# A change to a kernel

A Trainium2 kernel in Tile. Each change is traced through the code before it is run; then its result is given, and at the end why.

## The inputs

From the reference program:

~~~python
kernel_name = 'mk_cond_resid_d2_seqx_r4_52c477'
_drawn_inputs = setup_inputs
def setup_inputs(seed: int=0):
    np.random.seed(seed)
    _w = jnp.asarray
    def _rec_inputs():
        import jax
        import jax.numpy as jnp
        _rk = jax.random.key(seed)
        x = -0.000125 + 0.9999 * jax.random.normal(jax.random.fold_in(_rk, 1), (8, 256, 1024), jnp.float32)
        _lenS = 256 - jax.random.randint(jax.random.fold_in(_rk, 7), (8,), 0, max(1, 256 // 4) + 1, jnp.int32)
        _lenS2 = 256 - jax.random.randint(jax.random.fold_in(_rk, 8), (8,), 0, max(1, 256 // 4) + 1, jnp.int32)
        itok_B_0_7 = jax.random.randint(jax.random.fold_in(_rk, 11), (8,), 0, 8, jnp.int32)
        itok_B_0_15 = jax.random.randint(jax.random.fold_in(_rk, 12), (8,), 0, 16, jnp.int32)
        return (x, itok_B_0_7, itok_B_0_15)
    x, itok_B_0_7, itok_B_0_15 = _rec_inputs()
    def _L0_cond_setup():
        import jax, jax.numpy as jnp
        import numpy as np
        TOP_K = 2
        LANG_BIAS = 5.0
        SCALING = 32.0 / 16.0
        LANGUAGE_PAD_ID = -1
        key = jax.random.key(seed)
        ks = jax.random.split(key, 6)
        B, T, D, O, E, R = (4, 512, 1024, 1024, 8, 16)
        x = jax.random.normal(ks[0], (B, T, D), dtype=jnp.float32)
        language_ids = jax.random.randint(ks[1], (B,), 0, E).astype(jnp.int64)
        W = jax.random.normal(ks[2], (O, D), dtype=jnp.float32) * (1.0 / np.sqrt(D))
        Wr = jax.random.normal(ks[3], (E, D), dtype=jnp.float32) * (1.0 / np.sqrt(D))
        A = jax.random.normal(ks[4], (E, R, D), dtype=jnp.float32) * (1.0 / np.sqrt(D))
        Bm = jax.random.normal(ks[5], (O, R), dtype=jnp.float32) * 0.0
        Bm = jnp.broadcast_to(Bm, (E, O, R)) + jax.random.normal(ks[5], (E, O, R), dtype=jnp.float32) * 0.02
        return {'x': x, 'language_ids': language_ids, 'W': W, 'Wr': Wr, 'A': A, 'B': Bm}
    _L0_cond_all = _L0_cond_setup()
    _L0_cond_in = {k: v for k, v in _L0_cond_all.items() if k in ('W', 'Wr', 'A', 'B')}
    del _L0_cond_all
    def _L1_cond_setup():
        import jax, jax.numpy as jnp
        import numpy as np
        MAX_LORAS = 16
        IN, OUT = (1024, 1024)
        B, S = (8, 512)
        key = jax.random.key(seed)
        k1, k2, k3 = jax.random.split(key, 3)
        x = jax.random.normal(k1, (B, S, IN), dtype=jnp.float32)
        adapter_ids = jax.random.randint(k2, (B,), 0, MAX_LORAS)
        weight = jax.random.normal(k3, (MAX_LORAS, OUT, IN), dtype=jnp.float32) * 0.02
        return {'x': x, 'adapter_ids': adapter_ids, 'weight': weight}
    _L1_cond_all = _L1_cond_setup()
    _L1_cond_in = {k: v for k, v in _L1_cond_all.items() if k in ('weight',)}
    del _L1_cond_all
    return {'x': x, 'itok_B_0_7': itok_B_0_7, 'itok_B_0_15': itok_B_0_15, 'L0_cond_W': _L0_cond_in['W'], 'L0_cond_Wr': _L0_cond_in['Wr'], 'L0_cond_A': _L0_cond_in['A'], 'L0_cond_B': _L0_cond_in['B'], 'L1_cond_weight': _L1_cond_in['weight']}
def setup_inputs(seed=0):
    import zlib
    import numpy as np
    out = dict(_drawn_inputs(seed))
    spreads = {}
    factors = {'L0_cond_Wr': 4.977}
    for name, (base, spread) in spreads.items():
        noise = np.random.default_rng([zlib.crc32(name.encode()), seed]).standard_normal(out[name].shape)
        drawn = base * np.exp(spread * noise) if base else spread * noise
        out[name] = jnp.asarray(drawn.astype(out[name].dtype))
    for name, factor in factors.items():
        out[name] = (out[name] * factor).astype(out[name].dtype)
    return out
~~~

## The kernel

This version passes the check below.

~~~python
from contextlib import ExitStack
import concourse.bass as bass
import concourse.tile as tile
from concourse import mybir
from concourse.bass import ts
from concourse.masks import make_identity
from concourse._compat import with_exitstack
F32 = mybir.dt.float32
I32 = mybir.dt.int32
AF = mybir.ActivationFunctionType
ALU = mybir.AluOpType
AX = mybir.AxisListType
PSUM = bass.MemoryType.PSUM
P = 128
NE = 8
LANG_BIAS = 5.0
SCALING = 2.0
NEG = -3.0e38
WARM = 6
@with_exitstack
def kernel_body(
    ctx: ExitStack,
    tc: tile.TileContext,
    xT: bass.AP,
    lang: bass.AP,
    adapt: bass.AP,
    w11T: bass.AP,
    wT: bass.AP,
    awT: bass.AP,
    bT: bass.AP,
    w1: bass.AP,
    out: bass.AP,
):
    nc = tc.nc
    D = O = 1024
    E = NE
    ER = awT.shape[2] - E
    EA = ER + E
    R = ER // E
    NB = lang.shape[1]
    NAD = w1.shape[0]
    S = 256
    KC = D // P
    KH = KC // 2
    TH = NB * S // 2
    TQ = TH // 2
    OG = O // 2
    OQ = OG // 2
    C = TH // P
    CQ = C // 2
    SH = S // 2
    const = ctx.enter_context(tc.tile_pool(name="const", bufs=1))
    blocks = ctx.enter_context(tc.tile_pool(name="blocks", bufs=1))
    sub1 = ctx.enter_context(tc.tile_pool(name="sub1", bufs=1))
    sub2 = ctx.enter_context(tc.tile_pool(name="sub2", bufs=2))
    sub3 = ctx.enter_context(tc.tile_pool(name="sub3", bufs=1))
    psum = ctx.enter_context(tc.tile_pool(name="psum", bufs=1, space=PSUM))
    IJ = ("11", "12", "21", "22")
    xb = {ij: blocks.tile([P, KH, TH], F32, name=f"x{ij}") for ij in IJ}
    yb = {ij: blocks.tile([P, KH, TH], F32, name=f"y{ij}") for ij in IJ}
    wb = {ij: blocks.tile([P, KH, OG], F32, name=f"w{ij}") for ij in IJ}
    def flat(blk):
        return blk.rearrange("p k n -> p (k n)")
    def pair(name, n):
        return psum.tile([P, 2, TQ], F32, name=name, tag=f"pair{n}")
    def single(name, n):
        return psum.tile([P, TQ], F32, name=name, tag=f"single{n}")
    def halves(pair_):
        return [pair_[:, v, :] for v in range(2)]
    def singles(name):
        return [single(f"{name}{v}", v) for v in range(2)]
    role = [0, 1, 2]
    def roles(name):
        a, x, b = role
        role[:] = [x, b, a]
        return lambda which: pair(f"{which}_{name}", dict(A=a, X=x, B=b)[which])
    def yq(ij):
        return flat(yb[ij]).rearrange("p (q m n) -> p q m n", q=4, m=2)
    def xk(k, j, c):
        return xb[f"{k // KH + 1}{j+1}"][:, k % KH, c * TQ : (c + 1) * TQ]
    aw_sb = flat(yb["12"])[:, : KC * EA].rearrange("p (k e) -> p k e", k=KC)
    hT = [flat(yb["22"])[:, j * C * ER : (j + 1) * C * ER].rearrange("p (c e) -> p c e", c=C) for j in range(2)]
    QS = P // 4
    squares = [flat(yb["22"])[:, (2 + j) * C * ER : (3 + j) * C * ER] for j in range(2)]
    small = {}
    def rtile(shape, tag):
        if tag not in small:
            n = 1
            for s in shape[1:]:
                n *= s
            at = small.get(None, KC * EA)
            small[None] = at + n
            t = flat(yb["12"])[:, at : at + n]
            small[tag] = t if len(shape) == 2 else t.rearrange("p (c e) -> p c e", c=shape[1])
        return small[tag]
    b_sb = const.tile([ER, O], F32, name="b_sb")
    ids = const.tile([1, 2, NB], I32, name="ids")
    def load_x(queue, i, j, c, k0, k1):
        queue.dma_start(
            xb[f"{i+1}{j+1}"][:, k0:k1, c * TQ : (c + 1) * TQ], xT[i, j, c, k0:k1].rearrange("k p n -> p k n")
        )
    def load_w(i, j):
        nc.sync.dma_start(wb[f"{i+1}{j+1}"], wT[2 * i + j - 1])
    def load_w11(queue, h, k0, k1):
        queue.dma_start(
            wb["11"][:, k0:k1, h * OQ : (h + 1) * OQ], w11T[h, k0:k1].rearrange("k p n -> p k n")
        )
    def load_aw(queue, k0, k1):
        queue.dma_start(aw_sb[:, k0:k1, :], awT[k0:k1].rearrange("k p e -> p k e"))
    load_w11(nc.scalar, 0, 2, 3)
    load_x(nc.sync, 0, 0, 0, 2, 3)
    load_aw(nc.scalar, 2, 4)
    load_x(nc.sync, 0, 0, 0, 3, 4)
    load_w11(nc.scalar, 0, 3, 4)
    load_x(nc.sync, 0, 0, 0, 0, 1)
    load_w11(nc.scalar, 0, 0, 2)
    load_x(nc.sync, 0, 0, 0, 1, 2)
    load_aw(nc.scalar, 0, 2)
    load_w11(nc.sync, 1, 0, 4)
    load_x(nc.sync, 0, 0, 1, 0, 2)
    load_x(nc.sync, 0, 0, 1, 2, 4)
    load_aw(nc.sync, 4, 8)
    load_x(nc.sync, 1, 0, 0, 0, 4)
    load_x(nc.sync, 1, 0, 1, 0, 4)
    load_x(nc.sync, 0, 1, 0, 0, 4)
    load_x(nc.sync, 1, 1, 0, 0, 4)
    load_x(nc.sync, 0, 1, 1, 0, 4)
    load_x(nc.sync, 1, 1, 1, 0, 4)
    load_w(0, 1)
    nc.sync.dma_start(b_sb, bT)
    load_w(1, 1)
    load_w(1, 0)
    ident = const.tile([P, P], F32, name="ident")
    make_identity(nc, ident)
    desc_i = const.tile([P, E], I32, name="desc_i")
    nc.gpsimd.iota(desc_i, pattern=[[-1, E]], base=E, channel_multiplier=0)
    ecol_i = const.tile([P, E], I32, name="ecol_i")
    nc.gpsimd.iota(ecol_i, pattern=[[1, E]], base=0, channel_multiplier=0)
    desc = const.tile([P, E], F32, name="desc")
    nc.vector.tensor_copy(desc, desc_i)
    ecol = const.tile([P, E], F32, name="ecol")
    nc.vector.tensor_copy(ecol, ecol_i)
    nc.gpsimd.dma_start(ids[:, 0, :], lang)
    nc.gpsimd.dma_start(ids[:, 1, :], adapt)
    ids_f = const.tile([1, 2 * NB], F32, name="ids_f")
    bias = const.tile([P, NB, E], F32, name="bias")
    aid_i = const.tile([1, NB], I32, name="aid_i")
    ones = const.tile([1, P], F32, name="ones")
    nc.vector.memset(ones, 1.0)
    def use_ids(wide):
        nc.vector.tensor_tensor(
            bias,
            wide.unsqueeze(2).to_broadcast([P, NB, E]),
            ecol.unsqueeze(1).to_broadcast([P, NB, E]),
            ALU.is_equal,
        )
        nc.vector.tensor_scalar(bias, bias, LANG_BIAS, None, ALU.mult)
    def use_adapter_ids():
        nc.vector.tensor_copy(ids_f, ids.rearrange("o t b -> o (t b)"))
        wrap = const.tile([1, NB], F32, name="wrap")
        nc.vector.tensor_scalar(wrap, ids_f[:, NB:], 0.0, float(NAD), ALU.is_lt, ALU.mult)
        nc.vector.tensor_tensor(wrap, ids_f[:, NB:], wrap, ALU.add)
        nc.vector.tensor_scalar(aid_i, wrap, 0.0, float(NAD - 1), ALU.max, ALU.min)
    def copy(out_, x, scale=1.0):
        if scale == 1.0:
            nc.scalar.copy(out_, x)
        else:
            nc.scalar.activation(out_, x, AF.Copy, scale=scale)
    def tt(out_, x, y, op):
        nc.vector.tensor_tensor(out_, x, y, op)
    def add(out_, x, y):
        tt(out_, x, y, ALU.add)
    def minus(out_, x, y):
        tt(out_, x, y, ALU.subtract)
    def add_identity(blk, k0=0, k1=KH):
        d = bass.AP(blk.tensor, blk.offset + k0 * (OG + P), [blk.ap[0], [OG + P, k1 - k0], [1, P]])
        add(d, d, ident.unsqueeze(1).to_broadcast([P, k1 - k0, P]))
    hg = [const.tile([ER, 4, C, QS], F32, name=f"hg{j}") for j in range(2)]
    lg = [rtile([P, C, E], f"lg{j}") for j in range(2)]
    gate8 = {}
    projected = {}
    def project(j, c, banks=None, some=range(KC), first=True, last=True):
        if first:
            projected[j, c] = banks
        ps = projected[j, c]
        for k in some:
            for r in range(CQ):
                v, u = divmod(r, 2)
                nc.tensor.matmul(
                    ps[v][:, u * EA : (u + 1) * EA],
                    lhsT=xk(k, j, c)[:, ts(r, P)],
                    rhs=aw_sb[:, k, :],
                    start=(first and k == some[0] and u == 0),
                    stop=(last and k == some[-1]),
                    skip_group_check=True,
                )
    def take(j, c):
        ps = projected[j, c]
        b0 = (2 * j + c) * (CQ // 2)
        for v in range(2):
            two = slice(c * CQ + 2 * v, c * CQ + 2 * v + 2)
            h = ps[v][:, : 2 * EA].rearrange("p (u e) -> p u e", u=2)
            add(lg[j][:, two, :], h[:, :, ER:], bias[:, b0 + v, :].unsqueeze(1).to_broadcast([P, 2, E]))
            nc.scalar.copy(hT[j][:, two, :], h[:, :, :ER])
    def first_max(src, j, n):
        m = rtile([P, C], f"m{n}")
        place = rtile([P, C, E], f"place{n}")
        first = rtile([P, C], f"first{n}")
        hot = rtile([P, C, E], f"hot{n}")
        wide = [P, C, E]
        return m, hot, [
            lambda: nc.vector.tensor_reduce(m, src, AX.X, ALU.max),
            lambda: tt(place, src, m.unsqueeze(2).to_broadcast(wide), ALU.is_equal),
            lambda: tt(place, place, desc.unsqueeze(1).to_broadcast(wide), ALU.mult),
            lambda: nc.vector.tensor_reduce(first, place, AX.X, ALU.max),
            lambda: tt(hot, place, first.unsqueeze(2).to_broadcast(wide), ALU.is_equal),
        ]
    def gating(j):
        m1, hot1, ops1 = first_max(lg[j], j, 1)
        rest = rtile([P, C, E], "rest")
        m2, hot2, ops2 = first_max(rest, j, 2)
        dm = rtile([P, C], "dm")
        ex = rtile([P, C], "ex")
        den = rtile([P, C], "den")
        g1 = rtile([P, C], "g1")
        g2 = rtile([P, C], "g2")
        wide = [P, C, E]
        def onto_h():
            h = hT[j].rearrange("p c (e r) -> p (c e) r", r=R)
            g = hot1.rearrange("p c e -> p (c e)").unsqueeze(2).to_broadcast([P, C * E, R])
            tt(h, h, g, ALU.mult)
        ops = ops1 + [
            lambda: nc.vector.scalar_tensor_tensor(rest, hot1, NEG, lg[j], ALU.mult, ALU.add)
        ] + ops2 + [
            lambda: minus(dm, m2, m1),
            lambda: nc.scalar.activation(ex, dm, AF.Exp),
            lambda: nc.vector.tensor_scalar(den, ex, 1.0, None, ALU.add),
            lambda: nc.vector.reciprocal(g1, den),
            lambda: nc.vector.tensor_scalar(g1, g1, -SCALING if j else SCALING, None, ALU.mult),
            lambda: tt(g2, g1, ex, ALU.mult),
            lambda: tt(hot1, hot1, g1.unsqueeze(2).to_broadcast(wide), ALU.mult),
            lambda: tt(hot2, hot2, g2.unsqueeze(2).to_broadcast(wide), ALU.mult),
            lambda: add(hot1, hot1, hot2),
        ]
        return [(0.26, f) for f in ops] + [(us(2 * TQ), onto_h), (us(2 * TQ), lambda: turn(j))]
    def turn(j):
        nc.vector.transpose(squares[j], hT[j].rearrange("p n (b r) -> p b n r", b=4))
        v = squares[j].rearrange("p (b n) -> p b n", b=4)
        for a in range(4):
            for b in range(4):
                to = hg[j][b * QS : (b + 1) * QS, a].rearrange("p n q -> p (n q)")
                if a != b:
                    nc.sync.dma_start(to, v[a * QS : (a + 1) * QS, b])
                else:
                    nc.gpsimd.tensor_copy(to, v[a * QS : (a + 1) * QS, b])
    def turned(j, c):
        return hg[j][:, :, c * CQ : (c + 1) * CQ, :].rearrange("p a n q -> p n a q")
    bdiff = const.tile([ER, OG + 3 * OQ], F32, name="bdiff")
    def b_differences():
        minus(bdiff[:, :OG], b_sb[:, :OG], b_sb[:, OG:])
        for n, x in enumerate((b_sb[:, :OG], b_sb[:, OG:], bdiff[:, :OG])):
            minus(bdiff[:, OG + n * OQ : OG + (n + 1) * OQ], x[:, :OQ], x[:, OQ:])
    def b_part(rows):
        x = (b_sb[:, :OG], b_sb[:, OG:], bdiff[:, :OG])[rows]
        return x[:, :OQ], x[:, OQ:], bdiff[:, OG + rows * OQ : OG + (rows + 1) * OQ]
    now = {"pe": 0.0, "dve": 0.0}
    events = {}
    queue = []
    done = {}
    hold = [""]
    def us(n):
        return (n + 66) / 960
    def vec(t, fn, key=None):
        fn()
        now["dve"] += t
        done[key] = events[key] = now["dve"] + 0.1
    def event(name, later=0.0):
        events[name] = now["pe"] + later
    def free(q):
        return max((events[w] for w in q[1]), default=0.0) if all(w in events for w in q[1]) else None
    def ahead(until):
        while now["dve"] < until:
            may = [
                (t, i)
                for i, t in enumerate(map(free, queue))
                if t is not None and t < until and queue[i][2][0] in (hold[0] or queue[i][2][0])
            ]
            ready = [i for t, i in may if t <= now["dve"]]
            if ready:
                t, _, key, fn = queue.pop(ready[0])
                vec(t, fn, key)
            elif may:
                now["dve"] = min(may)[0]
            else:
                return
    def force(key):
        if key not in done:
            n = [q[2] for q in queue].index(key)
            for q in [q for q in queue[: n + 1] if free(q) is not None]:
                queue.remove(q)
                now["dve"] = max(now["dve"], free(q))
                vec(q[0], q[3], q[2])
        assert key in done, key
        now["pe"] = max(now["pe"], done[key] + 0.1)
    def after(t, fn, key=None):
        ahead(now["pe"])
        now["dve"] = max(now["dve"], now["pe"] + 0.2)
        vec(t, fn, key)
    def block_sums(fn, out_, x, y, n, what=(), name=None):
        w = KH // n
        cut = lambda t, c: t[:, c * w : (c + 1) * w, :]
        size = out_.shape[2] * w
        return [
            (us(size), what, f"{name}{c}", lambda c=c: fn(cut(out_, c), cut(x, c), cut(y, c))) for c in range(n)
        ]
    def w_sum(fn, out_, x, y, what=(), name=None):
        return block_sums(fn, wb[out_], wb[x], wb[y], 2, what, name)
    def negate_w(out_, x):
        for c in (0, 2):
            copy(wb[out_][:, c : c + 2], wb[x][:, c : c + 2], -1.0)
    def add_w(out_, x):
        for c in (0, 2):
            nc.gpsimd.dma_start(wb[out_][:, c : c + 2], wb[x][:, c : c + 2], accum_op=ALU.add)
    subs = {}
    NQ = TQ // 2
    spare = lambda at, n: flat(xb["11"])[:, at : at + n]
    def third(key, leaf, lhs, rhs, place, what):
        ra = lambda i, j: lhs()[:, j, ts(i, P)]
        rb = lambda i, j: rhs()[:, i, ts(j, NQ)]
        n0, n1 = slice(0, NQ), slice(NQ, TQ)
        t, own = {}, {}
        at = {"r13": 0, "r2": P, "r4": 2 * P, "q13": 3 * P, "q2": 3 * P + NQ, "q4": 3 * P + 2 * NQ}
        me = f"{key}:L{leaf}"
        def op(name, tag, fn, x, y, what):
            width = P if name[0] == "r" else NQ
            def run():
                if place == 0:
                    t[name] = sub3.tile([P, width], F32, name=f"{name}_{key}{leaf}", tag=tag)
                elif place == 3:
                    t[name] = flat(yb["12"])[:, 2048 + at[tag] : 2048 + at[tag] + width]
                else:
                    t[name] = spare(1536 + (place - 1) * 1152 + at[tag], width)
                fn(t[name], *(t[v] if isinstance(v, str) else v() for v in (x, y)))
            return us(width), what, f"{me}.{name}", run
        A, B = (lambda i, j: lambda: ra(i, j)), (lambda i, j: lambda: rb(i, j))
        ops = [
            op("r1", "r13", add, A(1, 0), A(1, 1), what),
            op("q1", "q13", minus, B(0, 1), B(0, 0), what),
            op("r2", "r2", minus, "r1", A(0, 0), what),
            op("q2", "q2", minus, B(1, 1), "q1", what),
            op("r4", "r4", minus, A(0, 1), "r2", what),
            op("q4", "q4", minus, B(1, 0), "q2", what),
        ]
        ops3 = [
            op("r3", "r13", minus, A(0, 0), A(1, 0), (f"{me}.5", f"{me}.r2")),
            op("q3", "q13", minus, B(1, 1), B(0, 1), (f"{me}.5", f"{me}.q2")),
        ]
        def piece(n, acc=None, banks=None, fresh=False):
            if n in (1, 5):
                own[n] = (single(f"P{n}_{key}{leaf}", n // 5) if banks is None else banks[n // 5])[:, n0]
            for x in {3: ("r4",), 4: ("q4",), 5: ("r1", "q1"), 6: ("r2", "q2", "P1"), 7: ("r3", "q3", "P6")}.get(n, ()):
                force(f"{me}.{x}")
            out_, l, r = {
                1: lambda: (own[1], ra(0, 0), rb(0, 0)),
                2: lambda: (acc[:, 0, n0], ra(0, 1), rb(1, 0)),
                3: lambda: (acc[:, 0, n1], t["r4"], rb(1, 1)),
                4: lambda: (acc[:, 1, n0], ra(1, 1), t["q4"]),
                5: lambda: (own[5], t["r1"], t["q1"]),
                6: lambda: (own[1], t["r2"], t["q2"]),
                7: lambda: (own[1], t["r3"], t["q3"]),
            }[n]()
            nc.tensor.matmul(out_, lhsT=l, rhs=r, start=(n in (1, 5) or fresh and n in (2, 4)), stop=True, skip_group_check=True)
            now["pe"] += 0.432
            event(f"{me}.{n}", 0.2)
        def take(n, dest, base=None, sub=False):
            cut = lambda v: {1: v[:, 0, n0], 6: v[:, 0, n1], 5: v[:, :, n1]}[n]
            if n == 7:
                cut = lambda v: v[:, 1, :].rearrange("p (j n) -> p j n", j=2)
            src = own[5 if n == 5 else 1]
            if n in (5, 7):
                src = src.unsqueeze(1).to_broadcast([P, 2, NQ])
            evict(NQ if n in (1, 6) else TQ, cut(dest), src, None if base is None else cut(base), f"{me}.P{n}", sub)
        return ops, ops3, piece, take
    def make_subs(key, w, x, leaves=(), what=(), last=(), place=0, early=False):
        before = (f"{last}:P7",) if last else ()
        leaf2 = what + ((f"{last}:L2.7",) if last else ())
        def a(i, j):
            return wb[w][:, 2 * j : 2 * j + 2, i * OQ : (i + 1) * OQ]
        def b(i, j):
            return xb[x][:, 2 * i : 2 * i + 2, j * TQ : (j + 1) * TQ]
        t = {}
        def op(name, fn, x, y, what):
            pool = sub2 if name[1] == "2" else sub1
            width = OQ if name[0] == "s" else TQ
            def run():
                if place and name[1] == "1":
                    at = 0 if name[0] == "s" else 512
                    t[name] = spare(at, 2 * width).rearrange("p (k n) -> p k n", k=2)
                else:
                    t[name] = pool.tile([P, 2, width], F32, name=f"{name}_{key}", tag=name)
                fn(t[name], *(t[v] if isinstance(v, str) else v for v in (x, y)))
            return us(2 * width), what, f"{key}.{name}", run
        late = [
            (us(2 * OQ), (f"{key}:P6",), f"{key}.s4", lambda: minus(t["s2"], a(0, 1), t["s2"])),
            (us(2 * TQ), (f"{key}:P6",), f"{key}.t4", lambda: minus(t["t2"], b(1, 0), t["t2"])),
        ]
        deep = {}
        if 2 in leaves:
            deep[2] = third(key, 2, lambda: a(0, 1), lambda: b(1, 0), 0, leaf2)
        if 3 in leaves:
            deep[3] = third(key, 3, lambda: t["s2"], lambda: b(1, 1), 1, (f"{key}:P6",))
        if 4 in leaves:
            deep[4] = third(key, 4, lambda: a(1, 1), lambda: t["t2"], 3 if early else 2, (f"{key}:P6",))
        subs[key] = (a, b, t, late, deep)
        return [
            op("s1", add, a(1, 0), a(1, 1), what),
            op("t1", minus, b(0, 1), b(0, 0), what),
            op("s2", minus, "s1", a(0, 0), what),
            op("t2", minus, b(1, 1), "t1", what),
        ] + (deep[2][0] if 2 in leaves else []) + [
            op("s3", minus, a(0, 0), a(1, 0), what + before),
            op("t3", minus, b(1, 1), b(0, 1), what + before),
        ]
    def evict(n, dest, acc, base=None, key=None, sub=False):
        if base is None:
            copy(dest, acc, -1.0 if sub else 1.0)
            done[key] = now["pe"] + us(n) + 0.2
        else:
            after(us(n), lambda: minus(dest, base, acc) if sub else add(dest, acc, base), key)
    def multiply(up=None, tokens=None):
        def mm(acc, lhs, rhs, first=False, rows=None, c=0, part=(0, 1), ms=(0, 1)):
            steps = [(lhs[:, k, ts(m, P)], rhs[:, k, :], m) for k in part for m in ms] if part else []
            if up is not None and rows is not None:
                steps += [(up[rows][:, ts(m, P)], turned(tokens, c), m) for m in ms]
            for i, (l, r, m) in enumerate(steps):
                nc.tensor.matmul(
                    acc[:, m, :],
                    lhsT=l,
                    rhs=r,
                    start=(first and i < len(ms)),
                    stop=(i >= len(steps) - len(ms)),
                    skip_group_check=True,
                )
                now["pe"] += 0.859
        return mm
    def opening(key, dest):
        idle = pair("idle", 2)
        for i in range(WARM):
            nc.tensor.matmul(idle[:, 0, :P], lhsT=ident, rhs=ident, start=True, stop=True)
        mm = multiply()
        ops = make_subs(key, "11", "11")
        sums_of = [ops[i][3] for i in range(6)]
        a, b, t, late, _ = subs.pop(key)
        X = pair(f"X_{key}", 0)
        A = pair(f"A_{key}", 1)
        add_identity(wb["11"], 0, 2)
        mm(X, a(0, 1), b(1, 0), True, part=(0,))
        project(0, 0, singles("ps_h_0_0"), (2,), last=False)
        mm(X, a(0, 1), b(1, 0), part=(1,))
        nc.scalar.copy(dest[:, 0], X)
        project(0, 0, None, (3,), False, False)
        mm(A, a(0, 0), b(0, 0), True, part=(0,))
        project(0, 0, None, (0,), False, False)
        mm(A, a(0, 0), b(0, 0), part=(1,))
        project(0, 0, None, (1,), False, False)
        use_adapter_ids()
        add_identity(wb["11"], 2, 4)
        for f in sums_of[:4]:
            f()
        q1, q2, q3 = (dest[:, q] for q in (1, 2, 3))
        ops, ops3, piece, out = third(key, 5, lambda: t["s1"], lambda: t["t1"], 0, ())
        for o in ops[:2]:
            vec(o[0], o[3], o[2])
        add(dest[:, 0], A, dest[:, 0])
        wide = pair("ids_wide", 2)[:, 0, :NB]
        nc.tensor.matmul(wide, lhsT=ones, rhs=ids_f[:, :NB], start=True, stop=True)
        use_ids(wide)
        own = halves(pair(f"P5_{key}", 0))
        B = pair(f"B_{key}", 2)
        def both(n):
            out(n, q3)
            out(n, q1)
        def add_B(q):
            for m, n in ((0, 2 * NQ), (1, NQ)):
                add(q[:, m, :n], B[:, m, :n], q[:, m, :n])
        piece(1, banks=own)
        piece(5, banks=own)
        both(1)
        mm(A, t["s2"], t["t2"])
        event(f"{key}:P6")
        for o in ops[2:]:
            vec(o[0], o[3], o[2])
        for f in sums_of[4:]:
            f()
        for o in ops3:
            vec(o[0], o[3], o[2])
        late[0][3]()
        next_leaf = third(key, 3, lambda: t["s2"], lambda: b(1, 1), 3, ())
        for o in next_leaf[0]:
            vec(o[0], o[3], o[2])
        late[1][3]()
        piece(6)
        both(6)
        for n in (2, 3, 4):
            piece(n, B, fresh=True)
        project(0, 0, None, (KH,), False, False)
        piece(7)
        both(7)
        add(q1, A, q1)
        for q in (q3, q1):
            out(5, q, q)
        add_B(q3)
        project(0, 0, None, range(KH + 1, KC), False)
        take(0, 0)
        ops, ops3, piece, out = next_leaf
        mm(A, t["s3"], t["t3"])
        add(dest[:, 3], A, dest[:, 3])
        quarter = halves(pair("ps_h_0_1", 0))
        chunk = lambda k: project(0, 1, quarter, (k,), k == 0, k == KC - 1)
        chunk(0)
        piece(1)
        out(1, q1, q1)
        piece(5)
        for o in ops3:
            vec(o[0], o[3], o[2])
        chunk(1)
        piece(6)
        out(6, q1, q1)
        next_leaf = third(key, 4, lambda: a(1, 1), lambda: t["t2"], 0, ())
        for o in next_leaf[0]:
            vec(o[0], o[3], o[2])
        chunk(2)
        for n in (2, 3, 4):
            piece(n, B)
        chunk(3)
        piece(7)
        out(7, q1, q1)
        last_out = out
        ops, ops3, piece, out = next_leaf
        last_out(5, q1, q1)
        add_B(q1)
        chunk(4)
        chunk(5)
        piece(1)
        out(1, q2)
        piece(5)
        for o in ops3:
            vec(o[0], o[3], o[2])
        chunk(6)
        piece(6)
        out(6, q2)
        for n in (2, 3, 4):
            piece(n, A)
        chunk(7)
        piece(7)
        out(7, q2)
        add_identity(wb["22"])
        negate_w("21", "21")
        b_differences()
        out(5, q2, q2)
        add(q2, A, q2)
    def product(key, base, dest, lora=None, tokens=None, sub=False, joined=None):
        a, b, t, late, deep = subs.pop(key)
        mm = multiply(dict(zip("01d", b_part(lora))) if lora is not None else None, tokens)
        new = roles(key)
        old = [base[:, q] if base is not None else None for q in range(4)]
        at = [dest[:, q] for q in range(4)]
        def need(*names):
            for n in names:
                force(f"{key}.{n}")
        def put(q, acc, more=False, name=None):
            evict(2 * TQ, at[q], acc, at[q] if more else old[q], f"{key}.{name}", sub)
        def join(q):
            if joined is not None:
                y, x = joined
                nc.gpsimd.dma_start(y[:, q], x[:, q], accum_op=ALU.add)
                events[f"{key}:join{q}"] = now["dve"] + 8.0
        own = list(deep[2][1]) if 2 in deep else []
        own += late[:1] + (deep[3][0] if 3 in deep else []) + late[1:] + (deep[4][0] if 4 in deep else [])
        own += (deep[3][1] if 3 in deep else []) + (deep[4][1] if 4 in deep else [])
        rest = list(queue)
        queue[:] = [q for q in rest if q[2].startswith(key)] + own + [q for q in rest if not q[2].startswith(key)]
        A = new("A")
        mm(A, a(0, 0), b(0, 0), True)
        X = new("X")
        nc.scalar.copy(X, A)
        if 2 in deep:
            _, _, piece, take = deep[2]
            B = new("B")
            if key == "2":
                need("s1", "t1")
                mm(B, t["s1"], t["t1"], True, ms=(0,))
            piece(1)
            take(1, at[0], old[0], sub)
            up_late = key in ("2", "5")
            if key != "2":
                need("s1", "t1")
                mm(B, t["s1"], t["t1"], True, None if up_late else "1", 1, ms=(0,))
            piece(5)
            need("s2", "t2")
            mm(A, t["s2"], t["t2"])
            event(f"{key}:P6", 0.2)
            put(1, A, name="A6")
            piece(6)
            take(6, at[0], old[0], sub)
            mm(B, t["s1"], t["t1"], True, "1", 1, ms=(1,))
            if up_late:
                mm(B, None, None, False, "1", 1, part=(), ms=(0,))
            put(3, B, name="B5")
            for n in (2, 3, 4):
                piece(n, X)
            mm(X, None, None, False, "0", 0, part=())
            piece(7)
            take(7, at[0], old[0], sub)
            take(5, at[0], at[0], sub)
            put(0, X, True, "X2")
        else:
            B = new("B")
            need("s1", "t1")
            mm(B, t["s1"], t["t1"], True, "1", 1)
            put(3, B, name="B5")
            need("s2", "t2")
            mm(A, t["s2"], t["t2"])
            event(f"{key}:P6", 0.2)
            put(1, A, name="A6")
            mm(X, a(0, 1), b(1, 0), False, "0", 0)
            put(0, X, name="X2")
        join(0)
        need("s3", "t3", "A6")
        mm(A, t["s3"], t["t3"])
        event(f"{key}:P7", 0.2)
        put(3, A, True, "A7")
        join(3)
        if 4 in deep:
            _, _, piece4, take4 = deep[4]
            piece4(1)
            take4(1, at[2], old[2], sub)
        if 3 in deep:
            hold[0] = key
            _, _, piece, take = deep[3]
            force(f"{key}.X2")
            piece(1, banks=halves(X))
            take(1, at[1], at[1], sub)
            force(f"{key}.B5")
            mm(B, None, None, False, "d", 1, part=())
            piece(5, banks=halves(X))
            if 4 in deep:
                piece4(5)
            piece(6)
            take(6, at[1], at[1], sub)
            if 4 in deep:
                piece4(6)
                take4(6, at[2], old[2], sub)
            for n in (2, 3, 4):
                piece(n, B)
            piece(7)
            take(7, at[1], at[1], sub)
            take(5, at[1], at[1], sub)
            if 4 in deep:
                force(f"{key}.A7")
                mm(A, None, None, False, "1", 0, part=())
        elif 4 in deep:
            need("s4", "B5")
            mm(B, t["s2"], b(1, 1), False, "d", 1, ms=(0,))
            piece4(5)
            mm(B, t["s2"], b(1, 1), False, "d", 1, ms=(1,))
            piece4(6)
            take4(6, at[2], old[2], sub)
        else:
            need("s4", "B5")
            mm(B, t["s2"], b(1, 1), False, "d", 1)
        put(1, B, True, "B3")
        join(1)
        if 4 in deep:
            if 3 not in deep:
                force(f"{key}.A7")
                mm(A, None, None, False, "1", 0, part=())
            for n in (2, 3, 4):
                piece4(n, A)
            piece4(7)
            take4(7, at[2], old[2], sub)
            take4(5, at[2], at[2], sub)
            put(2, A, True, "A4")
        else:
            need("t4", "A7")
            mm(A, a(1, 1), t["t2"], False, "1", 0)
            put(2, A, name="A4")
        join(2)
        hold[0] = ""
        ahead(now["pe"])
    todo = []
    def pump(place, last=7):
        share = sum(t[0] for t in todo) / (last - place + 1)
        i = 0
        while i < len(todo) and (share > 0.3 or place == last):
            if todo[i][1] > place:
                i += 1
                continue
            t, _, fn = todo.pop(i)
            fn()
            share -= t
    def pieces(fn, out_, x, y, n):
        return [(t, 0, f) for t, _, _, f in block_sums(fn, out_, x, y, n)]
    half_of = lambda ij, i: flat(xb[ij])[:, i * KH * OG : (i + 1) * KH * OG].rearrange(
        "p (k n) -> p k n", k=KH
    )
    rawset = [
        {"12": half_of("12", 0), "22": half_of("12", 1), "11": wb["12"], "21": wb["11"], "t": wb["21"]},
        {"12": half_of("21", 0), "11": half_of("21", 1), "22": half_of("22", 0), "21": half_of("22", 1), "t": wb["22"]},
    ]
    s_last = []
    syset = [
        [lambda i=i: spare(i * 512, 512) for i in range(3)] + [lambda: s_last[0]],
        [lambda i=i: spare(1536 + i * 512, 512) for i in range(4)],
    ]
    sums, adapter = {}, {}
    order = [b for b in range(NB // 2, NB)] + [b for b in range(NB // 2)]
    def load_w1(u, *which):
        if u >= NB:
            return
        if u not in adapter:
            b = order[u]
            adapter[u] = nc.sync.value_load(aid_i[0:1, b : b + 1], min_val=0, max_val=NAD - 1)
        for ij in which:
            i, g = int(ij[0]) - 1, int(ij[1]) - 1
            nc.sync.dma_start(
                rawset[u % 2][ij], w1[bass.ds(adapter[u], 1), g, i].rearrange("a p k n -> p (a k) n")
            )
    def prep_w1(u, first):
        v = rawset[u % 2]
        return (
            [(0.69, first, lambda: add_identity(v["11"])), (0.69, first, lambda: add_identity(v["22"]))]
            + [(t[0], first, t[2]) for t in pieces(minus, v["12"], v["12"], v["11"], 2)]
            + [(t[0], first, t[2]) for t in pieces(minus, v["t"], v["22"], v["12"], 2)]
        )
    def yhalf(b):
        j, r = divmod(b, NB // 2)
        c, s = divmod(r, 2)
        def half(i, k):
            v = yq(f"{k+1}{j+1}").rearrange("p (r c) m n -> p r c m n", c=2)[:, :, c]
            return v[:, :, :, s * S + i * SH : s * S + (i + 1) * SH]
        return half
    def prep_y(u):
        half = yhalf(order[u])
        if not s_last:
            s_last.append(sub1.tile([P, 512], F32, name="s_last", tag="s3"))
        sums[u] = [t().rearrange("p (r m n) -> p r m n", r=2, m=2) for t in syset[u % 2]]
        s1, s2, s3, s4 = sums[u]
        return [
            (0.69, 0, lambda: add(s1, half(1, 0), half(1, 1))),
            (0.69, 0, lambda: minus(s2, s1, half(0, 0))),
            (0.69, 0, lambda: minus(s3, half(0, 0), half(1, 0))),
            (0.69, 0, lambda: minus(s4, half(0, 1), s2)),
        ]
    def adapt(u):
        b = order[u]
        half = yhalf(b)
        s1, s2, s3, s4 = sums[u]
        w = rawset[u % 2]
        accs = {}
        new = roles(f"1_{u}")
        def mm(name, lhs, rhs, first=False):
            if first:
                accs[name] = new(name)[:, 0, :]
            for k in range(KH):
                nc.tensor.matmul(
                    accs[name],
                    lhsT=lhs[:, k // 2, k % 2, :],
                    rhs=rhs[:, k, :],
                    start=(first and k == 0),
                    stop=(k == KH - 1),
                    skip_group_check=True,
                )
            return accs[name]
        def store(i, o0=0, o1=O, queue=nc.sync):
            r = b * S + i * SH
            queue.dma_start(out[r : r + SH, o0:o1], z[i][:, o0:o1])
        z = [
            pool.tile([P, O], F32, name=f"z_{u}_{i}", tag=tag)
            for i, (pool, tag) in enumerate(((sub1, "t1"), (sub1, "t3")) if u % 2 else ((sub2, "t2"), (sub2, "t2")))
        ]
        c11, c12, c21, c22 = (z[i][:, ts(j, OG)] for i in range(2) for j in range(2))
        if u + 1 == NB:
            adapt_last(half, sums[u], w, z, mm, store)
            return
        neg = b >= NB // 2
        join = minus if neg else add
        def onto(dest, acc):
            join(dest, dest, acc)
        def first(dest, acc):
            copy(dest, acc, -1.0 if neg else 1.0)
        first(c11, mm("A", half(0, 0), w["11"], True))
        for t in pieces(minus, w["11"], w["t"], w["11"], 2):
            t[2]()
        pump(1)
        first(c22, mm("B", s1, w["12"], True))
        load_w1(u + 2, "12")
        pump(2)
        first(c12, mm("A", s2, w["t"]))
        for t in pieces(minus, w["t"], w["21"], w["t"], 2):
            t[2]()
        pump(3)
        onto(c11, mm("X", half(0, 1), w["21"], True))
        load_w1(u + 2, "21")
        pump(4)
        onto(c22, mm("A", s3, w["11"]))
        load_w1(u + 2, "11")
        pump(5)
        onto(c12, mm("B", s4, w["22"]))
        store(0)
        load_w1(u + 2, "22")
        pump(6)
        first(c21, mm("A", half(1, 1), w["t"]))
        store(1)
        pump(7)
    def adapt_last(half, sy, w, z, mm, store):
        s1, s2, s3, s4 = sy
        m = OG // 2
        accs = [t[:, :m] for t in singles("A_last")]
        c11, c12, c21, c22 = (z[i][:, ts(j, OG)] for i in range(2) for j in range(2))
        def in_two(lhs, rhs, first=False):
            for v, acc in enumerate(accs):
                for k in range(KH):
                    nc.tensor.matmul(
                        acc,
                        lhsT=lhs[:, k // 2, k % 2, :],
                        rhs=rhs[:, k, ts(v, m)],
                        start=(first and k == 0),
                        stop=(k == KH - 1),
                        skip_group_check=True,
                    )
                yield ts(v, m), acc
        for o, acc in in_two(half(0, 0), w["11"], True):
            copy(c11[:, o], acc)
        for t in pieces(minus, w["11"], w["t"], w["11"], 2):
            t[2]()
        copy(c22, mm("B", s1, w["12"], True))
        for o, acc in in_two(s2, w["t"]):
            copy(c12[:, o], acc)
        for t in pieces(minus, w["t"], w["21"], w["t"], 2):
            t[2]()
        add(c11, mm("X", half(0, 1), w["21"], True), c11)
        for o, acc in in_two(s3, w["11"]):
            add(c22[:, o], acc, c22[:, o])
        store(1, OG, O)
        add(c12, mm("B", s4, w["22"]), c12)
        store(0)
        ends = in_two(half(1, 1), w["t"])
        o, acc = next(ends)
        nc.vector.tensor_copy(c21[:, o], acc)
        store(1, 0, m)
        o, acc = next(ends)
        nc.scalar.copy(c21[:, o], acc)
        store(1, m, OG, nc.scalar)
    ctx.enter_context(tc.manual_schedule())
    y11, y12, y21, y22 = (yq(ij) for ij in IJ)
    def run(ops):
        for o in ops:
            vec(o[0], o[3], o[2])
    def add_x(out_, x, k0=0, k1=KH):
        nc.gpsimd.dma_start(xb[out_][:, k0:k1], xb[x][:, k0:k1], accum_op=ALU.add)
    def add_raw(out_, i, j):
        for c in range(2):
            nc.gpsimd.dma_start(
                xb[out_][:, :, c * TQ : (c + 1) * TQ], xT[i, j, c].rearrange("k p n -> p k n"), accum_op=ALU.add
            )
    def raw(out_, i, j):
        for c in range(2):
            nc.sync.dma_start(xb[out_][:, :, c * TQ : (c + 1) * TQ], xT[i, j, c].rearrange("k p n -> p k n"))
    opening("1", y21)
    add_w("21", "22")
    add_w("11", "21")
    done.clear()
    now["pe"], now["dve"] = 0.0, 6.0
    event("S2", 16.0)
    after(0.4, lambda: take(0, 1))
    for i, (t, f) in enumerate(gating(0)):
        vec(t, f, "gates0")
    project(1, 0, halves(pair("ps_h_1_0", 2)))
    now["pe"] += 7.5
    subs2 = make_subs("2", "12", "21", (2, 4), early=True)
    run(subs2[:2])
    after(0.4, lambda: take(1, 0))
    run(subs2[2:])
    project(1, 1, singles("ps_h_1_1"))
    now["pe"] += 7.5
    force("gates0")
    after(0.4, lambda: take(1, 1))
    landed = const.tile([ER, 4], F32, name="landed")
    nc.gpsimd.tensor_copy(landed, hg[0][:, :, 0, 0])
    for k in (0, 2):
        add_x("12", "11", k, k + 2)
    event("T1", 17.0)
    for k in (0, 2):
        add_x("22", "12", k, k + 2)
    event("T2", 30.0)
    queue += [(t, (), f"gate{i}", f) for i, (t, f) in enumerate(gating(1))]
    queue += make_subs("5", "21", "12", (2, 3, 4), ("T1",), "2", 1)
    product("2", y21, y11, 0, 0)
    negate_w("12", "12")
    add_w("12", "11")
    event("S4", 10.0)
    raw("21", 0, 1)
    add_raw("21", 1, 1)
    event("T3", 30.0)
    queue += make_subs("6", "11", "22", (2, 4), ("T2", "S2"), "5", 0)
    product("5", None, y22, 1, 1)
    negate_w("21", "22")
    add_w("21", "11")
    event("S3", 10.0)
    raw("12", 1, 1)
    event("x22", 14.0)
    queue += make_subs("3", "12", "12", (2, 4), ("x22", "S4"), "6", 1)
    product("6", y21, y21, sub=True)
    add_raw("22", 1, 0)
    event("T4", 20.0)
    queue += make_subs("7", "21", "21", (2,), ("T3", "S3"), "3", 0)
    product("3", y22, y12, 2, 1, joined=(y12, y21))
    load_w1(0, "21", "12", "22", "11")
    event("w0", 18.0)
    queue += make_subs("4", "22", "22", (2, 3, 4), ("T4",), "7", 1)
    product("7", y21, y21, joined=(y22, y21))
    queue += [(t, ("w0",), f"4.w{i}", f) for i, (t, _, f) in enumerate(prep_w1(0, 0))]
    y0 = []
    def prep_y0(i):
        y0[:] = y0 or prep_y(0)
        y0[i][2]()
    queue += [(0.6, ("4:L3.7", "7:join2"), f"4.y{i}", lambda i=i: prep_y0(i)) for i in range(4)]
    product("4", y21, y21, 1, 0)
    for q in list(queue):
        q[3]()
    load_w1(1, "22", "12", "11", "21")
    role[1:] = role[2], role[1]
    for u in range(NB):
        if u + 1 < NB:
            todo += prep_y(u + 1)
            todo += prep_w1(u + 1, 4)
        adapt(u)
def kernel(
    x,
    itok_B_0_7,
    itok_B_0_15,
    L0_cond_W,
    L0_cond_Wr,
    L0_cond_A,
    L0_cond_B,
    L1_cond_weight,
):
    import numpy as np
    import concourse.bacc as bacc
    from concourse.bass_utils import run_bass_kernel_spmd
    x, W, Wr, A, Bm, W1 = (
        np.asarray(v) for v in (x, L0_cond_W, L0_cond_Wr, L0_cond_A, L0_cond_B, L1_cond_weight)
    )
    NB, S, D = x.shape
    O = W.shape[0]
    E, R, _ = A.shape
    def k_major(m):
        return m.T.reshape(D // P, P, m.shape[0])
    arrays = {
        "xT": x.reshape(2, 2, 512, 2, 4, P).transpose(3, 0, 1, 4, 5, 2),
        "lang": np.asarray(itok_B_0_7).reshape(1, NB),
        "adapt": np.asarray(itok_B_0_15).reshape(1, NB),
        "w11T": W[:512, :512].reshape(2, 256, 4, P).transpose(0, 2, 3, 1),
        "wT": W.reshape(2, 512, 2, 4, P).transpose(0, 2, 4, 3, 1).reshape(4, P, 4, 512)[1:],
        "awT": np.concatenate([k_major(A.reshape(E * R, D)), k_major(Wr)], 2),
        "bT": Bm.transpose(0, 2, 1).reshape(E * R, O),
        "w1": W1.reshape(-1, 2, O // 2, 2, 4, P).transpose(0, 1, 3, 5, 4, 2),
    }
    arrays = {f"{n}_dram": np.ascontiguousarray(a) for n, a in arrays.items()}
    nc = bacc.Bacc("TRN2", target_bir_lowering=False, num_devices=1)
    args = [
        nc.dram_tensor(n, a.shape, mybir.dt.from_np(a.dtype), kind="ExternalInput").ap()
        for n, a in arrays.items()
    ]
    args.append(nc.dram_tensor("out_dram", (NB * S, O), F32, kind="ExternalOutput").ap())
    with tile.TileContext(nc) as tc:
        kernel_body(tc, *args)
    r = run_bass_kernel_spmd(nc, [arrays], core_ids=[0])
    return r.results[0]["out_dram"].reshape(NB, S, O)
~~~

## The check

Each version is built for the chip and then run in the instruction-level simulator with its race detector on. The run must end, and the outputs must be finite and agree with the reference within bounds. A version can fail by a data race, a semaphore race, a deadlock, NaN or inf, wrong values, a read of memory that it has not written, or a refusal by the build. The simulator fills memory that was never written with NaN and refuses most reads of bytes that still belong to an earlier tile. Tile gives a tile its slot at its first write; tiles of one tag take their slots in the order in which the code first writes them, while other ready work may be reordered; a deadlock over slots is found when the kernel is built.

## Change 1, to the kernel above

~~~diff
--- before.py
+++ after.py
@@ -878,7 +878,7 @@
         vec(t, f, "gates0")
     project(1, 0, halves(pair("ps_h_1_0", 2)))
     now["pe"] += 7.5
-    subs2 = make_subs("2", "12", "21", (2, 4), early=True)
+    subs2 = make_subs("2", "12", "21", (2, 3, 4), early=True)
     run(subs2[:2])
     after(0.4, lambda: take(1, 0))
     run(subs2[2:])
~~~

### Trace

1. One hunk. `make_subs("2", "12", "21", (2, 4), early=True)` gains leaf 3. This builds `deep[3] = third(key, 3, ..., 1, (f"{key}:P6",))`. Its temporaries are `spare(1536 + at)`, columns of `xb["11"]`; its sums join `own`; `product("2", ...)` takes the `if 3 in deep:` branch, with `halves(X)` as banks and `hold[0] = key`.

2. Do the new scratch bytes hurt live data? The six slots run over elements 1536 to 2688 of the 4096 in `xb["11"]`. Its last readers are the `add_x("12", "11", k, k + 2)` DMAs, issued before `product("2")`. Tile records that write-after-read and orders it. Product 5's `s1`, `t1` occupy 0 to 1536, so they are disjoint.

3. PSUM: TQ = 512, so a pair is two banks and a single one; 3 x 2 + 2 = 8. Leaf 3 uses X's two banks after `force(f"{key}.X2")`, and leaf 4 the singles. `2.X2`, `2.B5` and `2.A7` are all recorded by `put`. No key is missing.

4. The schedule itself is computed by `now`, `queue` and `hold`, so the branch alters the order of emission. Question: are the `gate{i}` operations still emitted before their reader? They are 20 small ones at 0.26, then `onto_h` and `turn(1)` at 1.135 each. Only `ahead` can reach them early; `force` takes `queue[: n + 1]`, and product entries are put ahead of gates.

5. Start values. DVE: 6, +0.4, +7.47 (gates0), +1.74, +0.4, +5.08, +0.4 = about 21.5. PE: 15. T1 = 32.

6. Product 2, first part. A ends at PE 18.4, B's half 20.2, piece 1 at 20.6, piece 5 at 21.0, A6 at 24.45. DVE is at 21.8, so `ahead(24.45)` emits 11 gates and reaches 24.7. The put brings 25.8 and the take of 6 brings 26.15.

7. Next, `put(3, B)` at PE 28.3. `P6` is now free and `own` stands first: leaf 2's r3, q3, then s4, then leaf 3's r1, q1, r2, q2, to 28.4; the put gives 29.7. At piece 7, PE 31.8: r4, q4, t4, leaf 4's r1, q1, to 31.9; the two takes and X2 give 34.3. At A7, PE 35.2: leaf 4's r2, q2, r4, q4, then the put gives 36.5. No gate fits; 11 remain, `turn(1)` last.

8. Now `hold[0] = "2"`. The filter `queue[i][2][0] in (hold[0] or queue[i][2][0])` admits only keys beginning with 2; a gate begins with g. Leaf 3 and 4 run with only their r3, q3 sums admitted. At piece 7 (PE 41.2) and at `put(1, B)` (PE 43.0) the DVE has idle model time, yet `ahead` returns with nothing. Leaf 4's takes and A4 bring DVE to 47.2 with PE 44.7. `hold[0] = ""; ahead(now["pe"])` then does nothing, since 47.2 > 44.7. Eleven gates are still unemitted.

9. Does product 5 emit them before use? Its queue is the 5 sums, `own`, then gates. Base is None, so `take(1)`, `put(1, A)` and `take(6)` go through `copy`, which never calls `ahead`. `need("s1", "t1")`, the forces of r1, q1, `need("s2", "t2")` and r2, q2 pop only 5 entries, all ahead of the gates.

10. Then `mm(B, t["s1"], t["t1"], True, "1", 1, ms=(1,))` appends `turned(tokens, c)` with tokens = 1, which is `hg[1]`. The sole writers of `hg[1]` are the DMAs and copies in `turn(1)`, still queued. So the matmul precedes every write of `hg[1]` in program order; no dependency can make it wait for a later write. The first `after` in that product, `take(5, at[0], at[0], sub)`, comes later. The margin is eleven operations, about 4.6 in model time, beyond any rounding above.

11. Without leaf 3 the `elif 4 in deep` branch sets no hold, so such idle time goes to the gates; this agrees with the earlier version passing.

12. Weighing: scratch, banks and keys hold. The certain fault is the read of never-written `hg[1]` by product 5's low-rank matmul. It is met as an unwritten read before any NaN from it could reach an output. The forecast is G, with NaN the nearest alternative.

Verdict before the run: it reads memory that it has not written, or goes out of bounds (chance of passing: 4 in 100).

### Result

The version read memory that it had not written, or went out of bounds.

~~~text
RuntimeError: Attempt to read data for sbuf tensor hg1_131 (id: 30) accessed memory that's uninitialized
~~~

## Trying a fix

Step 10 found it: `hg1_131` is `hg[1]`, read uninitialized by product 5's low-rank matmul while step 8's eleven gates, `turn(1)` among them, remain queued. Emission belongs before `product("5", ...)`, because its early `put(1, A)` already overwrites `hT[1]` in `yb["22"]`.

~~~diff
--- before.py
+++ after.py
@@ -898,4 +898,6 @@
     queue += make_subs("5", "21", "12", (2, 3, 4), ("T1",), "2", 1)
     product("2", y21, y11, 0, 0)
+    for key in [q[2] for q in queue if q[2].startswith("gate")]:
+        force(key)
     negate_w("12", "12")
     add_w("12", "11")
~~~

Every remaining gate is emitted in queue order before product 5 reads `hg[1]` or writes over `hT[1]` and `squares[1]`. Gates have no event conditions, so `force` can always take them, and they need no new tile. Model time moves on by about 5, which may reorder later sums; their event and slot dependencies still hold. The failed run did not reach what comes after the former stop, a modest remaining risk. Chance of passing: 87 in 100.

The patched version passed the check.

The run confirms that emitting the remaining gates before product 5 closes the fault; it does not test leaf 3's model times, and the patched version was not run on a chip. The patch cures: `hg[1]` is now written before it is read, with leaf 3 kept. The loop moves the DVE's model clock on by about 4.6, and through `force` the PE's by about 7.4, from 44.7 to 52.0. The same loop directly before `product("5", None, y22, 1, 1)` would also emit the gates before that read.

## Why change 1 failed

The deciding rule, from the code, is that a read emitted before its first write has no producer to wait for. Before the change the `elif 4 in deep:` branch set no hold, so idle DVE time in product 2 was open to the gates; nothing forced them before product 5. The hold is not the whole of it: leaf 3's sums and evictions also fill DVE time, and a recount of the model without the hold still leaves `turn(1)` queued when product 5 begins. A chip would be harmed too (not run): the matmul would take whatever bytes the SBUF held.

The trace in hindsight. The forecast was right, with the real cause. Steps 8 to 10 decided it: gates still queued after product 2, then a matmul on `hg[1]` before `turn(1)`.

Step 6 is false: "emits 11 gates". Leaf 2's r3 and q3 are free from 21.2 and stand first, so those two and 9 gates are emitted.

Step 7 is false: "No gate fits". At A7 leaf 4's r4 and q4 leave room for two gates. Its lists shift too: s4 and all six leaf 3 sums precede B5; t4 and leaf 4's r1, q1, r2, q2 precede the take of 7. The 11 remaining is still right, as 9 + 2 were emitted.

Step 8 is false in one detail: at piece 7 `ahead` still emits leaf 4's q3, to about 40.4, before it returns with DVE time idle.

Step 11 inferred the earlier version's gate timing without a recount. The trace also passed over a second hazard that the patched version closes: product 5's `put(1, A)` writes the bytes of `hT[1]`, which `onto_h` had yet to read.

To carry over. When a change alters what a hand-written emission model emits, or when, check that every queued producer is still emitted before its first reader. Include added work that fills the model's idle time, branches that filter the queue, as `hold[0] = key` does, and readers whose path never calls `ahead`.
